# A change to a kernel

A Trainium2 kernel in Tile for eight cores. Each change is traced through the code before it is run; then its result is given, and at the end why.

## The inputs

From the reference program:

~~~python
kernel_name = 'mk_seq_postln_d2_jaxref_r8_9cd775'
~~~

The reference program's inputs, by name, type and shape, before any split over the cores:

~~~text
L0_attn_x: bfloat16 [1, 2048, 128]
L0_attn_Q_w: bfloat16 [16, 128, 64]
L0_attn_Q_b: bfloat16 [16, 64]
L0_attn_K_w: bfloat16 [16, 128, 64]
L0_attn_K_b: bfloat16 [16, 64]
L0_attn_V_w: bfloat16 [16, 128, 64]
L0_attn_V_b: bfloat16 [16, 64]
L0_attn_O_w: bfloat16 [16, 64, 128]
L0_attn_O_b: bfloat16 [128]
L0_ffn_w1_w: bfloat16 [512, 128]
L0_ffn_w1_s: bfloat16 [512]
L0_ffn_w2_w: bfloat16 [512, 128]
L0_ffn_w2_s: bfloat16 [512]
L0_ffn_h1_w: bfloat16 [512, 512]
L0_ffn_h1_s: bfloat16 [512]
L0_ffn_h2_w: bfloat16 [512, 512]
L0_ffn_h2_s: bfloat16 [512]
L0_ffn_w3_w: bfloat16 [128, 512]
L0_ffn_w3_s: bfloat16 [128]
L1_attn_wq: bfloat16 [128, 128]
L1_attn_bq: bfloat16 [128]
L1_attn_wk: bfloat16 [128, 128]
L1_attn_bk: bfloat16 [128]
L1_attn_wv: bfloat16 [128, 128]
L1_attn_bv: bfloat16 [128]
L1_attn_wo: bfloat16 [128, 128]
L1_attn_bo: bfloat16 [128]
L1_attn_wfq: bfloat16 [128, 128]
L1_attn_bfq: bfloat16 [128]
L1_attn_wfg: bfloat16 [128, 128]
L1_attn_bfg: bfloat16 [128]
L1_attn_up: bfloat16 [16, 1, 8]
L1_attn_uz: bfloat16 [16, 1, 8]
L1_ffn_W: bfloat16 [128, 128]
L1_ffn_b: bfloat16 [128]
L1_ffn_lora_down: bfloat16 [4, 100]
L1_ffn_lora_up: bfloat16 [50, 4]
L1_ffn_down_aux: bfloat16 [100, 128]
L1_ffn_up_aux: bfloat16 [128, 50]
~~~

## The kernel

This version passes the check below. Parts that the changes do not touch are left out, as marked.

~~~python
import ml_dtypes
import numpy as np
import concourse.bass as bass
from concourse import mybir
DT = mybir.dt
ACT = mybir.ActivationFunctionType
ALU = mybir.AluOpType
AX = mybir.AxisListType
F32, BF, F16, F32R, I32 = DT.float32, DT.bfloat16, DT.float16, DT.float32r, DT.int32
ET = mybir.EngineType
NLE = "natural_log_exp_and_others"
EPS = 1e-5
NCB = 128 + 128 + 256 + 128 + 16
def input_shard_spec():
    return {}
def _consts():
    p = np.arange(128)
    ident = np.eye(128, dtype=np.float32)
    step = (np.arange(128)[None, :] - p[:, None] >= 0).astype(np.float32)
    half = np.zeros((128, 2, 128), np.float32)
    half[:, 0, :64] = 1
    half[:, 1, 64:] = 1
    cen = ident - 1.0 / 128
    blk = (p[:, None] // 8 == np.arange(16)[None, :]).astype(np.float32)
    cb = np.concatenate([ident, step, half.reshape(128, 256), cen, blk], axis=1)
    j = (8 * np.arange(256)[None, :] + np.arange(8)[:, None]).reshape(-1)
    jc = j - 1024
    jl = jc & 7
    jh = jc - jl
    sq = jc.astype(np.int64) ** 2
    s2 = (sq >> 12) << 12
    s1 = ((sq >> 4) & 255) << 4
    s0 = sq & 15
    one = np.ones_like(jc)
    jf = np.stack([-s2, -s1, -s0, jh, jl, -one] * 3 + [one]).astype(np.float32)
    sel = np.zeros((19, 4, 32), np.float32)
    for i in range(18):
        sel[i, :, 8 + i] = 1
    sel = np.repeat(sel.reshape(19, 1, 128), 4, axis=1).reshape(19, 512)
    rid = (8 * (128 * np.arange(2)[None, None, :] + p[None, :, None]) + np.arange(8)[:, None, None]).astype(np.float32)
    b16 = lambda a: np.ascontiguousarray(a).astype(ml_dtypes.bfloat16)
    return b16(cb), b16(jf), b16(sel), np.ascontiguousarray(rid)
def kernel(tc, ins, outs):
    nc = tc.nc
    groups = [list(range(8))]
    cb_d, jf_d, sel_d, rid_d = (
        nc.inline_tensor(a, name=n) for a, n in zip(_consts(), ("c_big", "c_jf", "c_sel", "c_rid"))
    )
    x_d = ins["L0_attn_x"][0]
    out_d = outs[0][0]
    wp = tc.alloc_tile_pool(name="w", bufs=1)
    PSUM = bass.MemoryType.PSUM
    psS = tc.alloc_tile_pool(name="psS", bufs=2, space=PSUM)
    psX = tc.alloc_tile_pool(name="psX", bufs=1, space=PSUM)
    psM = [tc.alloc_tile_pool(name=f"psM{i}", bufs=1, space=PSUM) for i in range(2)]
    sp0 = tc.alloc_tile_pool(name="l0s", bufs=1)
    def T(shape, dt, name, pool=None, **kw):
        return (pool or wp).tile(list(shape), dt, name=name, **kw)
    V, S, G, P, Y = nc.vector, nc.scalar, nc.gpsimd, nc.tensor, nc.sync
    MM = lambda o, l, r, st=True, sp=True: P.matmul(o, l, r, start=st, stop=sp)
    def slot():
        return psS.tile([128, 2, 512], F32, name="st")
    def slotx():
        return psX.tile([128, 2, 512], F32, name="px")
    cnt = [0]
    def bank(dt=F32, i=None):
        if i is None:
            i = cnt[0] % 2
            cnt[0] += 1
        return psM[i].tile([128, 512 if dt == F32 else 1024], dt, name=f"bank{i}", tag=f"bank{i}")
# ... lines 71 to 73 left out
    cb = T([128, NCB], BF, "cb")
# ... lines 75 to 78 left out
    ow = T([128, 8, 128], BF, "ow", sp0)
    xT = T([128, 1, 2048], BF, "xT")
    xk = T([128, 16, 128], BF, "xk")
    NB = 22
# ... lines 83 to 87 left out
    S.dma_start(out=cb[:, 0:128], in_=cb_d[:, 0:128])
# ... lines 89 to 92 left out
    S.dma_start(out=kw[:, 0:4], in_=hv("L0_attn_K_w")[:, 0:4])
    Y.dma_start(out=qw[:, 0:4], in_=hv("L0_attn_Q_w")[:, 0:4])
    S.dma_start(out=brow[0:8], in_=r2("L0_attn_Q_b"))
    Y.dma_start_transpose(out=xT[:], in_=x_d)
    Y.dma_start(out=cb[:, 128:NCB], in_=cb_d[:, 128:NCB])
    Y.dma_start(out=xk[:], in_=xkv)
    Y.dma_start(out=kw[:, 4:16], in_=hv("L0_attn_K_w")[:, 4:16])
    Y.dma_start(out=qw[:, 4:16], in_=hv("L0_attn_Q_w")[:, 4:16])
    Y.dma_start(out=vw[:], in_=hv("L0_attn_V_w"))
    Y.dma_start(out=ow[:], in_=ins["L0_attn_O_w"].rearrange("(g a) d m -> (a d) g m", a=2))
    Y.dma_start(out=brow[8:16], in_=r2("L0_attn_V_b"))
    for i, n in enumerate(("bq", "bv", "bfq", "bfg")):
        Y.dma_start(out=brow[16 + i : 17 + i], in_=rowv("L1_attn_" + n))
    for i, n in enumerate(("up", "uz")):
        Y.dma_start(out=brow[20 + i : 21 + i], in_=ins["L1_attn_" + n].rearrange("h o d -> o (h d)"))
    r1 = T([1, 4, 128], BF, "r1")
    for i, n in enumerate(("L1_attn_bq", "L1_attn_bo", "L1_ffn_b", "L0_attn_O_b")):
        Y.dma_start(out=r1[:, i], in_=rowv(n))
# ... lines 111 to 114 left out
    w3t = T([128, 4, 128], BF, "w3t", sp0)
    sb = T([128, 4, 512], BF, "sb", sp0)
    sb3 = T([128, 128], BF, "sb3", sp0)
    for i, n in enumerate(("w1", "w2", "h1", "h2")):
        Y.dma_start(out=sb[:, i], in_=ins[f"L0_ffn_{n}_s"][None, :].broadcast_to([128, 512]))
    Y.dma_start(out=sb3[:], in_=ins["L0_ffn_w3_s"][None, :].broadcast_to([128, 128]))
    wqt = T([128, 1, 128], BF, "wqt", sp0)
    for n, t in (("w1", w1t), ("w2", w2t), ("h1", h1t), ("h2", h2t), ("w3", w3t)):
        Y.dma_start_transpose(out=t[:], in_=ins[f"L0_ffn_{n}_w"][:, :])
    Y.dma_start_transpose(out=wqt[:], in_=ins["L1_attn_wq"][:, :])
    wl = T([128, 7, 128], BF, "wl")
    for i, n in enumerate(("attn_wq", "attn_wk", "attn_wv", "attn_wfq", "attn_wfg", "ffn_W", "attn_wo")):
        Y.dma_start(out=wl[:, i], in_=ins["L1_" + n][:, :])
    wop = T([128, 4, 128], BF, "wop", sp0)
    G.memset(wop[:].bitcast(F32), 0.0)
    wov = ins["L1_attn_wo"].rearrange("(g a d) m -> a d g m", a=4, d=8)
    for a in range(4):
        Y.dma_start(out=wop[32 * a : 32 * a + 8], in_=wov[a])
    jf = T([19, 2048], BF, "jf")
    sel = T([19, 4, 4, 32], BF, "sel")
    Y.dma_start(out=jf[:], in_=jf_d[:, :])
    Y.dma_start(out=sel[:], in_=sel_d[:, :].rearrange("i (g a d) -> i g a d", g=4, a=4))
    Y.dma_start(
        out=sel[18:19, :, :, 0:8], in_=ins["L1_attn_bk"].rearrange("(o g a d) -> o g a d", o=1, g=4, a=4)
    )
    dax = T([100, 128], BF, "dax", sp0)
    uax = T([128, 50], BF, "uax", sp0)
    ldn = T([4, 100], BF, "ldn", sp0)
    lup = T([50, 4], BF, "lup", sp0)
    Y.dma_start(out=dax[:], in_=ins["L1_ffn_down_aux"][:, :])
    Y.dma_start(out=uax[:], in_=ins["L1_ffn_up_aux"][:, :])
    Y.dma_start(out=ldn[:], in_=ins["L1_ffn_lora_down"][:, :])
    Y.dma_start(out=lup[:], in_=ins["L1_ffn_lora_up"][:, :])
    rid = T([128, 2], F32, "rid")
    Y.dma_start(out=rid[:], in_=rid_d[bass.ds(pid_s, 1)].rearrange("e p b -> (e p) b"))
    ident = cb[:, 0:128]
    half = cb[:, 256:512].rearrange("p (h c) -> p h c", h=2)
    cen = cb[:, 512:640]
    blk = cb[:, 640:656]
# ... lines 154 to 160 left out
    wkT = T([128, 8, 128], F32R, "wkT")
    def wk_transposes(lo, hi, eng):
        t = bank(BF)
        for g in range(lo, hi):
            P.transpose(t[:, 128 * (g - lo) : 128 * (g - lo) + 128], kw[:, 2 * g : 2 * g + 2].rearrange("p a d -> p (a d)"), ident)
        src = t[:, 0 : 128 * (hi - lo)].rearrange("p (g m) -> p g m", g=hi - lo)
        if eng is S:
            S.copy(wkT[:, lo:hi], src)
        else:
            V.tensor_copy(wkT[:, lo:hi], src)
# ... lines 171 to 177 left out
    def q_group(g):
        t = bank()
        for k in range(2):
            MM(t[:, 256 * k : 256 * k + 256], qw[:, 4 * g + 2 * k : 4 * g + 2 * k + 2].rearrange("p a d -> p (a d)"), xoT[:])
        for k in range(2):
            S.activation(
                qT[:, 2 * g + k], t[:, 256 * k : 256 * k + 256], ACT.Identity, bias=qb8[:, 2 * g + k : 2 * g + k + 1], scale=0.125
            )
    def y_group(g, par):
        t = bank()
        r = slice(64 * par, 64 * par + 64)
        for k in range(2):
            MM(t[:, 256 * k : 256 * k + 256], wkT[r, 2 * g + k], qT[r, 2 * g + k])
        V.tensor_copy(Yt[:, g, par::2], t[:].rearrange("p (k q) -> p k q", k=2))
    q_group(0)
    y_group(0, 0)
    y_group(0, 1)
    mask = T([128, 16], BF, "mask", sp0)
    V.tensor_copy(
        mask[:], cb[:, bass.ds(pid_v + 128, 128)].rearrange("p (t e) -> p t e", e=8)[:, :, 0]
    )
    ones_b = T([128, 256], BF, "ones_b", sp0)
# ... lines 200 to 209 left out
    G.memset(okl[:], 0.0)
    ok1 = T([128, 256], F32, "ok1")
    G.memset(ok1[:], 1.0)
    pairs = [(0,), (4, 12), (7, 9), (1, 15), (2, 14), (3, 13), (5, 11), (6, 10), (8,)]
    tiles = [(g, pr) for g in range(4) for pr in pairs]
    NT = len(tiles)
    stile, ptile, px, acc = {}, {}, {}, {}
    ABASE = (0, 256, 448, 560)
    AW = (256, 192, 112, 64)
    fresh = (0, 4, 9, 12)
    def segs(pr):
        off, res = 0, []
        for k in pr:
            n = 256 - 16 * k
            res.append((k, off, n))
            off += 2 * n
        return res, off
    def qk(i):
        g, pr = tiles[i]
        st = slot()
        stile[i] = st
        for k, off, n in segs(pr)[0]:
            for b in range(2):
                MM(
                    st[:, b, off : off + 2 * n].rearrange("p (h n) -> p h n", h=2),
                    xT[:, 0, 128 * k : 128 * k + 128],
                    Yt[:, g, 2 * b : 2 * b + 2, 16 * k : 256],
                )
    def ex(i):
        g, pr = tiles[i]
        sg, w = segs(pr)
        pt = sp0.tile([128, 2, 512], BF, name="pt", bufs=4)
        ptile[i] = pt
        S.activation(pt[:, :, 0:w], stile.pop(i)[:, :, 0:w], ACT.Exp)
        if g not in acc:
            acc[g] = sp0.tile([128, 4, 624], BF, name="acc", bufs=2)
        A = acc[g]
        for (k, off, n), e in zip(sg, (V, G)):
            v = pt[:, :, off : off + 2 * n].rearrange("p b (h n) -> p b h n", h=2)
            e.tensor_tensor(
                v[:, :, :, 0:16],
                v[:, :, :, 0:16],
                mask[:, None, None, :].broadcast_to([128, 2, 2, 16]),
                ALU.mult,
            )
        for k, off, n in sg:
            if k == 8:
                continue
            v = pt[:, :, off : off + 2 * n].rearrange("p b (h n) -> p b h n", h=2)
            jj = 2 if k == 9 else k // 4
            base = ABASE[jj] + AW[jj] - n
            av = A[:, :, base : base + n].rearrange("p (b h) n -> p b h n", b=2)
            if k in fresh:
                V.tensor_copy(av, v)
            else:
                V.tensor_tensor(av, av, v, ALU.add)
    lastpt = {}
    def av(i):
        g, pr = tiles[i]
        if g not in px:
            px[g] = slotx()
        pt = ptile.pop(i)
        if pr == (8,):
            lastpt[g] = pt
        for k, off, n in segs(pr)[0]:
            for b in range(2):
                MM(
                    px[g][:, b].rearrange("p (h n) -> p h n", h=2)[:, :, 16 * k : 256],
                    xk[:, k],
                    pt[:, b, off : off + 2 * n].rearrange("p (h n) -> p h n", h=2),
                    st=(k == 0),
                    sp=(k == 8),
                )
    pxs, rl, lnl = {}, {}, {}
    ctxT = T([128, 8, 256], F32R, "ctxT")
    def px_evac(g, engs):
        pxs[g] = sp0.tile([128, 4, 256], F32R, name="pxs", bufs=2)
        v = pxs[g][:].rearrange("p (b h) n -> p b (h n)", b=2)
        for b, e in enumerate(engs):
            (e.tensor_copy if e is V else e.copy)(v[:, b], px[g][:, b])
    def merge(g):
        A = acc[g]
        for jj in (2, 1, 0):
            o, o2, w2 = ABASE[jj], ABASE[jj + 1], AW[jj + 1]
            lo = o + AW[jj] - w2
            V.tensor_tensor(A[:, :, lo : lo + w2], A[:, :, lo : lo + w2], A[:, :, o2 : o2 + w2], ALU.add)
    def l_phase(g):
        A = acc[g]
        t = bank()
        tv = t[:].rearrange("p (k n) -> p k n", k=2)
        pv = lastpt[g][:, :, 0:256].rearrange("p b (h n) -> p b h n", h=2)
        for par in range(2):
            MM(tv, half[:, par], A[:, par::2, 0:256], st=(par == 0), sp=False)
        for par in range(2):
            MM(tv[:, :, 128:256], half[:, par], pv[:, :, par], st=False, sp=(par == 1))
        ln = lnl[g] = wp.tile([128, 512], F32, name="lnl", bufs=2)
        S.activation(ln[:], t[:], ACT.Ln)
        rl[g] = sp0.tile([128, 512], F32, name="rl", bufs=2)
        S.activation(rl[g][:], ln[:], ACT.Exp, scale=-1.0)
    def ln_check(g):
        tmp = wp.tile([128, 512], F32, name="lsq", bufs=1)
        G.tensor_tensor(tmp[:], lnl[g][:], lnl[g][:], ALU.mult)
        G.tensor_tensor(okl[:], okl[:], tmp[:], ALU.add)
    def ctx_phase(g, split=False):
        t = bank()
        for k in range(2):
            for par in range(2):
                MM(t[:, 256 * k : 256 * k + 256], vwp[:, 4 * g + 2 * k + par], pxs[g][:, 2 * k + par], st=(par == 0), sp=(par == 1))
        if split:
            for k in range(2):
                V.tensor_tensor(ctxT[:, 2 * g + k], t[:, 256 * k : 256 * k + 256], rl[g][:, 256 * k : 256 * k + 256], ALU.mult)
        else:
            V.tensor_tensor(ctxT[:, 2 * g : 2 * g + 2].rearrange("p k n -> p (k n)"), t[:], rl[g][:], ALU.mult)
    vwp = T([128, 16, 128], F32R, "vwp")
# ... lines 324 to 327 left out
    h2r = T([128, 4, 512], F32R, "h2r")
    w3s = T([128, 4, 128], F32, "w3s", sp0)
    w3r = T([128, 4, 128], F32R, "w3r")
    wor = T([128, 4, 128], F32R, "wor")
    va = T([128, 16, 16, 32], BF, "va")
    vap = va[:].rearrange("p a b c -> p (a b c)").bitcast(F32)
    zf = T([128, 8, 64], BF, "zf", sp0)
    wkp = T([128, 4, 4, 32], BF, "wkp")
    fq = T([128, 2, 16, 32], BF, "fq")
    wqb = T([128, 128], F32R, "wqb")
    bqr = T([1, 128], F32R, "bqr")
    def row_mean(name, src, n):
        m = T([src.shape[0], n], F32, name, sp0)
        V.tensor_reduce(m[:], src, axis=AX.X, op=ALU.add)
        V.tensor_scalar(m[:], m[:], 1.0 / 128, None, ALU.mult)
        return m
    mo, m3, mw = {}, {}, {}
    def p_v(par):
        G.tensor_copy(vwp[:, par::2, 64 * par : 64 * par + 64], vw[:, par::2])
        G.tensor_copy(vwp[:, par::2, 64 - 64 * par : 128 - 64 * par], zf[:])
    def p_ow(hf):
        r = slice(4 * hf, 4 * hf + 4)
        G.tensor_tensor(owr[:, r], ow[:, r], mo[0][:, r][:, :, None].broadcast_to([128, 4, 128]), ALU.subtract)
    def p_misc():
        G.memset(wkp[:].rearrange("p a b c -> p (a b c)").bitcast(F32), 0.0)
        G.tensor_copy(wkp[:, :, :, 0:8], wl[:, 1].rearrange("p (g a d) -> p g a d", g=4, a=4))
        G.memset(fq[:].rearrange("p a b c -> p (a b c)").bitcast(F32), 0.0)
        G.tensor_copy(wqb[:], wl[:, 0])
        G.tensor_copy(bqr[:], r1[:, 0])
    gprep = [lambda: G.memset(zf[:].rearrange("p a b -> p (a b)").bitcast(F32), 0.0), lambda: p_v(0), lambda: p_v(1)]
    gprep += [lambda: G.tensor_tensor(w1r[:], w1t[:, 0], sb[:, 0], ALU.mult)]
    gprep += [lambda: G.tensor_tensor(w2r[:], w2t[:, 0], sb[:, 1], ALU.mult)]
    gprep += [lambda: p_ow(0), lambda: p_ow(1)]
    for k in range(4):
        gprep.append(lambda k=k: G.tensor_tensor(h1r[:, k], h1t[:, k], sb[:, 2], ALU.mult))
    gprep += [lambda: G.tensor_tensor(w3s[:], w3t[:], sb3[:, None, :].broadcast_to([128, 4, 128]), ALU.mult)]
    for k in range(4):
        gprep.append(lambda k=k: G.tensor_tensor(h2r[:, k], h2t[:, k], sb[:, 3], ALU.mult))
    gprep += [lambda: G.tensor_tensor(w3r[:], w3s[:], m3[0][:, :, None].broadcast_to([128, 4, 128]), ALU.subtract)]
    gprep += [p_misc]
    for k in range(4):
        gprep.append(lambda k=k: G.memset(vap[:, 1024 * k : 1024 * k + 1024], 0.0))
    gprep += [lambda: G.memset(va[:, :, :, 8:9], 1.0)]
    gprep += [lambda: G.tensor_tensor(wor[:], wop[:], mw[0][:, :, None].broadcast_to([128, 4, 128]), ALU.subtract)]
    bcol = T([128, NB], F32, "bcol")
    bcol_r = T([128, 8], F32R, "bcol_r")
    bcb = T([128, 2], BF, "bcb")
    cr0 = T([1, 128], F32R, "cr0")
    rc = T([1, 4, 128], F32, "rc")
    wqfg = T([128, 2, 128], F32R, "wqfg")
    c1 = T([128, 1], F32, "c1")
    crow1 = T([1, 128], F32R, "crow1")
    wfT = T([128, 128], F32R, "wfT")
    bfr = T([1, 128], F32R, "bfr")
    upzB = T([128, 32], F32R, "upzB")
    Jf = T([128, 128], F32R, "Jf")
    def const0():
        t = bank(BF)
        P.transpose(t[:, 0:NB], brow[:], cb[0:NB, 0:NB])
        V.tensor_copy(bcol[:], t[:, 0:NB])
        V.tensor_copy(bcol_r[:], t[:, 8:16])
        V.tensor_copy(bcb[:], t[:, 16:18])
        m = row_mean("m_r1", r1[:], 4)
        V.tensor_tensor(rc[:], r1[:], m[:, :, None].broadcast_to([1, 4, 128]), ALU.subtract)
        V.tensor_copy(bfr[:], rc[:, 2])
        V.tensor_scalar(upzB[:, 0:16], blk, bcol[:, 20:21], None, ALU.mult)
        V.tensor_scalar(upzB[:, 16:32], blk, bcol[:, 21:22], None, ALU.mult)
        V.tensor_scalar(Jf[:], ident, 0.0, 1.0 / 128, ALU.mult, ALU.add)
    def const1():
        t = bank()
        for g in range(8):
            MM(t[0:1, 0:128], bcol_r[:, g : g + 1], owr[:, g], st=(g == 0), sp=(g == 7))
        V.tensor_tensor(cr0[:], t[0:1, 0:128], rc[:, 3], ALU.add)
    def prep_l1_a():
        t = bank()
        rhs = wl[:, 3:5].rearrange("p a m -> p (a m)")
        MM(t[:, 0:256], wqt[:, 0], rhs)
        MM(t[:, 256:257], wl[:, 3], bcb[:, 0:1], st=True, sp=False)
        MM(t[:, 256:257], wl[:, 4], bcb[:, 0:1], st=False, sp=True)
        MM(t[0:1, 384:512], bcb[:, 1:2], wl[:, 6])
        V.tensor_copy(wqfg[:].rearrange("p a m -> p (a m)"), t[:, 0:256])
        ca = T([128, 1], F32, "ca")
        V.tensor_tensor(ca[:], bcol[:, 18:19], bcol[:, 19:20], ALU.add)
        V.tensor_tensor(c1[:], t[:, 256:257], ca[:], ALU.add)
        cd = T([1, 128], F32, "cd")
        V.tensor_tensor(cd[:], t[0:1, 384:512], r1[:, 1], ALU.add)
        m = row_mean("m_cd", cd[:], 1)
        V.tensor_scalar(crow1[:], cd[:], m[:, 0:1], None, ALU.subtract)
    def prep_l1_b():
        ldT = T([100, 4], BF, "ldT", sp0)
        uaT = T([50, 128], BF, "uaT", sp0)
        t = bank(BF)
        P.transpose(t[0:100, 0:4], ldn[:], cb[0:4, 0:4])
        P.transpose(t[0:50, 128:256], uax[:], ident)
        V.tensor_copy(ldT[:], t[0:100, 0:4])
        V.tensor_copy(uaT[:], t[0:50, 128:256])
        t = bank()
        MM(t[0:4, 0:128], ldT[:], dax[:])
        MM(t[0:4, 128:256], lup[:], uaT[:])
        t12 = T([4, 256], BF, "t12", sp0)
        V.tensor_copy(t12[:], t[0:4, 0:256])
        t = bank()
        MM(t[:, 0:128], wl[:, 5], ident, st=True, sp=False)
        MM(t[:, 0:128], ident, ident, st=False, sp=False)
        MM(t[:, 0:128], t12[:, 0:128], t12[:, 128:256], st=False, sp=True)
        m = row_mean("m_wf", t[:, 0:128], 1)
        V.tensor_scalar(wfT[:], t[:, 0:128], m[:, 0:1], None, ALU.subtract)
    qk(0)
    qk(1)
    for i in range(NT + 1):
        g = i // 9
        s = i % 9
        if i < NT:
            ex(i)
        if i + 2 < NT:
            qk(i + 2)
        if i > 0:
            av(i - 1)
        if s == 0 and g > 0:
            px_evac(g - 1, (V, S) if g < 4 else (V, V))
            l_phase(g - 1)
        if i == NT:
            break
        if s == 7:
            merge(g)
        if s == 3 and g > 0:
            ln_check(g - 1)
        if g < 3:
            if g == 0 and s == 0:
                wk_transposes(2, 8, V)
            if s == 3:
                q_group(g + 1)
            if s == 4:
                y_group(g + 1, 0)
            if s == 5:
                y_group(g + 1, 1)
        if s == 2 and g > 0:
            ctx_phase(g - 1)
        if i >= 1 and gprep:
            gprep.pop(0)()
        if g == 0 and s == 4:
            mo[0] = row_mean("m_ow", ow[:], 8)
        if g == 1 and s == 3:
            m3[0] = row_mean("m_w3", w3s[:], 4)
        if g == 1 and s == 6:
            const0()
        if g == 2 and s == 4:
            mw[0] = row_mean("m_wo", wop[:], 4)
        if g == 2 and s == 6:
            const1()
        if g == 2 and s == 7:
            prep_l1_a()
        if g == 3 and s == 3:
            prep_l1_b()
    while gprep:
        gprep.pop(0)()
    ln_check(3)
    def o_proj(first):
        d = slot()[:, 0, 0:256]
        MM(d, cen, xoT[:], st=True, sp=False)
        MM(d, cr0[:], ones_r[:], st=False, sp=False)
        for g in range(6):
            MM(d, owr[:, g], ctxT[:, g], st=False, sp=False)
        if first:
            ctx_phase(3, split=True)
        for g in (6, 7):
            MM(d, owr[:, g], ctxT[:, g], st=False, sp=(g == 7))
        return d
    d_first = o_proj(True)
    sp0.release()
    sm = tc.alloc_tile_pool(name="sm", bufs=1)
    x2T = T([128, 256], F32R, "x2T")
    pay = T([128, 258], F16, "pay")
    def rstd(d, nm, sq_eng):
        sq = T([128, 256], F32R, "sq", sm)
        if sq_eng is S:
# ... lines 504 to 515 left out
    def mid(first):
# ... lines 517 to 531 left out
                c = 2 * k + o
                MM(fb[:, k, 256 * o : 256 * o + 256], w2r[:, 128 * c : 128 * c + 128], x1T[:])
            V.tensor_tensor(f2(hh, k), fb[:, k], f2(sa, k), ALU.mult)
        d2 = bank()
        dd = d2[:, 0:256]
        src = hh
        for li, wr in enumerate((h1r, h2r)):
            fc = slot()
            dst = T([128, 4, 256], F32R, f"hx{li}", sm)
            def hm(c, k):
                MM(fc[:, c // 2, 256 * (c % 2) : 256 * (c % 2) + 256], wr[:, k, 128 * c : 128 * c + 128], src[:, k], st=(k == 0), sp=(k == 3))
# ... lines 543 to 560 left out
    def unsafe_flag(ok, name):
        m = T([128, 1], F32, name + "m")
        V.tensor_reduce(m[:], ok[:], axis=AX.X, op=ALU.min)
        t = bank()
        MM(t[0:1, 0:1], m[:], ones_c[:])
        f = T([1, 1], I32, name + "f")
        V.tensor_scalar(f[:], t[0:1, 0:1], 127.5, None, ALU.is_lt)
        return nc.values_load(f[0:1, 0:1], min_val=0, max_val=1)
    def soft_rows(st, pn, sm_pool, src=None):
        mx = T([128, 2], F32, "fmx", sm_pool)
        for i in range(2):
            V.tensor_reduce(mx[:, i : i + 1], st[i], axis=AX.XY, op=ALU.max)
        nm = T([128, 1], F32, "fnm", sm_pool)
# ... lines 574 to 583 left out
    def to_keys(pn, sm_pool):
        pk = T([128, 16, 128], BF, "fpk", sm_pool)
        for q4 in range(2):
            t = bank(BF)
            for k in range(8):
                P.transpose(t[:, 128 * k : 128 * k + 128], pn[:, 8 * q4 + k], ident)
            V.tensor_copy(pk[:, 8 * q4 : 8 * q4 + 8], t[:].rearrange("p (k n) -> p k n", k=8))
        return pk
    def l0_exact():
        fb = tc.alloc_tile_pool(name="fb0", bufs=1)
# ... lines 594 to 634 left out
    xg = T([128, 8, 258], F16, "xg")
    with tc.collective(replica_groups=groups, shared_outs=[xg[:]], sems=1) as cc:
        (recv,) = cc.sems
        inc = cc.remote_dma_broadcast_einops(xg[:].bitcast(DT.int16), pay[:].bitcast(DT.int16), remote_sem=recv, repeat="R p f -> S p R f")
        cc.wait_inc(recv, inc, acquire=[xg[:]])
    S.preload_act_table(ACT.Tanh)
    cq = bank(i=0)
    mp = bank(i=1)
    MM(cq[:, 0:256], wqfg[:, 0], x2T[:])
    for b in range(2):
# ... lines 645 to 647 left out
        V.tensor_scalar(
            fq[:, b, :, 0:8], o.rearrange("p (h d) -> p h d", h=16), float(1 / np.sqrt(8.0)), None, ALU.mult
        )
    sl = tc.alloc_tile_pool(name="sl1", bufs=1)
    fk = T([128, 4, 8, 256], BF, "fk", sl)
    def kfeat_mm(g, c, t):
        tv = t.rearrange("p (r n) -> p r n", r=2)
        MM(tv, wkp[:, g].rearrange("p a d -> p (a d)"), xg[:, 2 * c : 2 * c + 2, 0:256], st=True, sp=False)
        MM(t, sel[:, g].rearrange("p a d -> p (a d)"), jf[:, 512 * c : 512 * c + 512], st=False, sp=True)
    def kfeat(g, c):
        t = bank(i=1)
        kfeat_mm(g, c, t[:])
        V.tensor_copy(fk[:, g, 2 * c : 2 * c + 2], t[:].rearrange("p (r n) -> p r n", r=2))
    def kfeat2(g, c2, t):
        for c in range(2):
            kfeat_mm(g, 2 * c2 + c, t[:, c])
        S.copy(fk[:, g, 4 * c2 : 4 * c2 + 4].rearrange("p r n -> p (r n)"), t[:].rearrange("p r n -> p (r n)"))
    def vproj2(c2, t):
        for u in range(8):
            s = 8 * c2 + u
            MM(t[:, u // 4, 128 * (u % 4) : 128 * (u % 4) + 128], xg[:, s // 2, 128 * (s % 2) : 128 * (s % 2) + 128], wl[:, 2])
        S.copy(
            va[:, 8 * c2 : 8 * c2 + 8, :, 0:8],
            t[:].rearrange("p a n -> p (a n)").rearrange("p (u h d) -> p u h d", u=8, h=16),
        )
# ... lines 673 to 677 left out
    tb = T([128, 1], F32, "tb")
    V.scalar_tensor_tensor(tb[:], mp[:, 0:1], 1.0 / 2048, c1[:], ALU.mult, ALU.add)
    cT = T([128, 256], F32R, "cT")
    S.activation(cT[:], cq[:, 0:256], ACT.Tanh, bias=tb[:])
    kt0 = slot()
    kfeat_mm(0, 0, kt0[:, 0])
    for b in range(2):
        MM(mp[:, 64 + 32 * b : 96 + 32 * b], cT[:, 128 * b : 128 * b + 128], upzB[:])
    ez = T([128, 2, 2, 16], F32, "ez")
    S.activation(ez[:], mp[:, 64:128].rearrange("p (b i h) -> p i b h", b=2, i=2), ACT.Exp, scale=-1.0)
    ezv = ez[:].rearrange("p i b h -> p i (b h)")
    fx = T([128, 6, 32], F32, "fx")
    S.activation(
        fx[:, 0:3], ezv[:, 1:2].broadcast_to([128, 3, 32]), ACT.Square, scale=float(np.sqrt(2.0) / 2048.0), bias=c2048[:]
    )
    kfeat_mm(0, 1, kt0[:, 1])
    S.copy(fk[:, 0, 0:4].rearrange("p r n -> p (r n)"), kt0[:].rearrange("p r n -> p (r n)"))
    kfeat2(0, 1, slot())
    vproj2(0, slotx())
    vproj2(1, slot())
    one = T([128, 32], F32, "one")
# ... lines 699 to 730 left out
        if g == 0:
            V.tensor_copy(fqT[:, 0], t[:, 0:256])
    V.tensor_copy(fqT[:, 1:4], t[:, 256:1024].rearrange("p (g n) -> p g n", g=3))
    t1 = [(g, hp, kp) for g in range(4) for kp in range(8) for hp in range(2)]
    N1 = len(t1)
    st1, pt1, lb1 = {}, {}, {}
    def qk1(i):
        g, hp, kp = t1[i]
        st = slotx() if i % 3 == 2 else slot()
        st1[i] = st
        for u in range(2):
            for a in range(2):
                h = 2 * hp + a
                r = slice(32 * h, 32 * h + 32)
                MM(st[:, a, 256 * u : 256 * u + 256], fk[r, g, kp, 128 * u : 128 * u + 128], fqT[r, g])
    def ex1(i):
        pt = sl.tile([128, 2, 512], BF, name="pt1", bufs=3)
        pt1[i] = pt
        S.activation(pt[:], st1.pop(i)[:], ACT.Exp)
    o1b = bank(i=0)
    def o1(g):
        return o1b[:, 256 * (g % 2) : 256 * (g % 2) + 256]
    def av1(i):
        g, hp, kp = t1[i]
        pt = pt1.pop(i)
        for u in range(2):
            for a in range(2):
                h = 2 * hp + a
                s = 2 * kp + u
                MM(
                    o1(g)[32 * h : 32 * h + 32],
                    va[:, s, 4 * g + h],
                    pt[:, a, 256 * u : 256 * u + 256],
                    st=(s == 0),
                    sp=(s == 15),
                )
    cn = T([128, 4, 256], F32R, "cn")
    def norm1(g, last=False):
        lb = T([128, 256], F32, "lb1", sl, bufs=2)
        V.stream_shuffle(lb[:], o1(g), [8] * 32)
        rb = T([128, 256], F32, "rb1", sl, bufs=2)
        if last:
            ll = T([128, 256], F32, "ll1", sl)
            S.activation(ll[:], lb[:], ACT.Ln)
            S.activation(rb[:], ll[:], ACT.Exp, scale=-1.0)
        else:
            V.reciprocal(rb[:], lb[:])
        V.tensor_tensor(cn[:, g], o1(g), rb[:], ALU.mult)
        tmp = T([128, 256], F32, "rchk", sl)
        V.tensor_scalar(tmp[:], lb[:], 1e30, 1e-20, ALU.min, ALU.max)
        V.tensor_tensor(tmp[:], tmp[:], lb[:], ALU.is_equal)
        V.tensor_tensor(ok1[:], ok1[:], tmp[:], ALU.mult)
    qk1(0)
    qk1(1)
    for i in range(N1):
        g, hp, kp = t1[i]
        ex1(i)
        if i + 2 < N1:
            qk1(i + 2)
        if i >= 1:
            av1(i - 1)
            if t1[i - 1][1:] == (1, 7):
                norm1(t1[i - 1][0])
        if g < 3 and kp >= 2 and hp == 0 and kp < 6:
            kfeat(g + 1, kp - 2)
    av1(N1 - 1)
    S.preload_act_table_set(NLE)
    norm1(3, last=True)
    y4 = T([128, 2, 128], BF, "y4")
    ci2 = T([128, 128], F32R, "ci2")
    V.tensor_copy(ci2[:], cen)
    def tail(first):
        d3 = bank(i=1)[:, 0:256]
        MM(d3, ci2[:], x2T[:], st=True, sp=False)
# ... lines 805 to 825 left out
    def l1_exact():
        fb = tc.alloc_tile_pool(name="fb1", bufs=1)
# ... lines 828 to 860 left out
~~~

## The check

Each version is built for the chip and then run in the instruction-level simulator with its race detector on. The run must end, and the outputs must be finite and agree with the reference within bounds. A version can fail by a data race, a semaphore race, a deadlock, NaN or inf, wrong values, a read of memory that it has not written, or a refusal by the build. The simulator fills memory that was never written with NaN and refuses most reads of bytes that still belong to an earlier tile. Tile gives a tile its slot at its first write; tiles of one tag take their slots in the order in which the code first writes them, while other ready work may be reordered; a deadlock over slots is found when the kernel is built.

## Change 1, to the kernel above

~~~diff
--- before.py
+++ after.py
@@ -32,20 +32,14 @@
     s1 = ((sq >> 4) & 255) << 4
     s0 = sq & 15
     one = np.ones_like(jc)
-    jf = np.stack([-s2, -s1, -s0, jh, jl, -one] * 3 + [one]).astype(np.float32)
-    sel = np.zeros((19, 4, 32), np.float32)
-    for i in range(18):
-        sel[i, :, 8 + i] = 1
-    sel = np.repeat(sel.reshape(19, 1, 128), 4, axis=1).reshape(19, 512)
+    jf = np.stack([-s2, -s1, -s0, jh, jl, -one] * 3).astype(np.float32)
     rid = (8 * (128 * np.arange(2)[None, None, :] + p[None, :, None]) + np.arange(8)[:, None, None]).astype(np.float32)
     b16 = lambda a: np.ascontiguousarray(a).astype(ml_dtypes.bfloat16)
-    return b16(cb), b16(jf), b16(sel), np.ascontiguousarray(rid)
+    return b16(cb), b16(jf), np.ascontiguousarray(rid)
 def kernel(tc, ins, outs):
     nc = tc.nc
     groups = [list(range(8))]
-    cb_d, jf_d, sel_d, rid_d = (
-        nc.inline_tensor(a, name=n) for a, n in zip(_consts(), ("c_big", "c_jf", "c_sel", "c_rid"))
-    )
+    cb_d, jf_d, rid_d = (nc.inline_tensor(a, name=n) for a, n in zip(_consts(), ("c_big", "c_jf", "c_rid")))
     x_d = ins["L0_attn_x"][0]
     out_d = outs[0][0]
     wp = tc.alloc_tile_pool(name="w", bufs=1)
@@ -118,29 +112,29 @@
     for i, n in enumerate(("w1", "w2", "h1", "h2")):
         Y.dma_start(out=sb[:, i], in_=ins[f"L0_ffn_{n}_s"][None, :].broadcast_to([128, 512]))
     Y.dma_start(out=sb3[:], in_=ins["L0_ffn_w3_s"][None, :].broadcast_to([128, 128]))
-    wqt = T([128, 1, 128], BF, "wqt", sp0)
+    wqt = T([128, 1, 128], BF, "wqt")
     for n, t in (("w1", w1t), ("w2", w2t), ("h1", h1t), ("h2", h2t), ("w3", w3t)):
         Y.dma_start_transpose(out=t[:], in_=ins[f"L0_ffn_{n}_w"][:, :])
     Y.dma_start_transpose(out=wqt[:], in_=ins["L1_attn_wq"][:, :])
     wl = T([128, 7, 128], BF, "wl")
     for i, n in enumerate(("attn_wq", "attn_wk", "attn_wv", "attn_wfq", "attn_wfg", "ffn_W", "attn_wo")):
         Y.dma_start(out=wl[:, i], in_=ins["L1_" + n][:, :])
-    wop = T([128, 4, 128], BF, "wop", sp0)
+    wop = T([128, 4, 128], BF, "wop")
     G.memset(wop[:].bitcast(F32), 0.0)
     wov = ins["L1_attn_wo"].rearrange("(g a d) m -> a d g m", a=4, d=8)
     for a in range(4):
         Y.dma_start(out=wop[32 * a : 32 * a + 8], in_=wov[a])
-    jf = T([19, 2048], BF, "jf")
-    sel = T([19, 4, 4, 32], BF, "sel")
-    Y.dma_start(out=jf[:], in_=jf_d[:, :])
-    Y.dma_start(out=sel[:], in_=sel_d[:, :].rearrange("i (g a d) -> i g a d", g=4, a=4))
-    Y.dma_start(
-        out=sel[18:19, :, :, 0:8], in_=ins["L1_attn_bk"].rearrange("(o g a d) -> o g a d", o=1, g=4, a=4)
-    )
-    dax = T([100, 128], BF, "dax", sp0)
-    uax = T([128, 50], BF, "uax", sp0)
-    ldn = T([4, 100], BF, "ldn", sp0)
-    lup = T([50, 4], BF, "lup", sp0)
+    cj = T([128, 2048], BF, "cj")
+    G.memset(cj[:].bitcast(F32), 0.0)
+    for a in range(4):
+        Y.dma_start(out=cj[32 * a + 8 : 32 * a + 26], in_=jf_d[:, :])
+    bkr = T([4, 4, 32], BF, "bkr", sp0)
+    G.memset(bkr[:], 0.0)
+    Y.dma_start(out=bkr[:, :, 0:8], in_=ins["L1_attn_bk"].rearrange("(g a d) -> g a d", g=4, a=4))
+    dax = T([100, 128], BF, "dax")
+    uax = T([128, 50], BF, "uax")
+    ldn = T([4, 100], BF, "ldn")
+    lup = T([50, 4], BF, "lup")
     Y.dma_start(out=dax[:], in_=ins["L1_ffn_down_aux"][:, :])
     Y.dma_start(out=uax[:], in_=ins["L1_ffn_up_aux"][:, :])
     Y.dma_start(out=ldn[:], in_=ins["L1_ffn_lora_down"][:, :])
@@ -179,6 +173,7 @@
         t = bank()
         for k in range(2):
             MM(t[:, 256 * k : 256 * k + 256], qw[:, 4 * g + 2 * k : 4 * g + 2 * k + 2].rearrange("p a d -> p (a d)"), xoT[:])
+        yield
         for k in range(2):
             S.activation(
                 qT[:, 2 * g + k], t[:, 256 * k : 256 * k + 256], ACT.Identity, bias=qb8[:, 2 * g + k : 2 * g + k + 1], scale=0.125
@@ -188,10 +183,14 @@
         r = slice(64 * par, 64 * par + 64)
         for k in range(2):
             MM(t[:, 256 * k : 256 * k + 256], wkT[r, 2 * g + k], qT[r, 2 * g + k])
+        yield
         V.tensor_copy(Yt[:, g, par::2], t[:].rearrange("p (k q) -> p k q", k=2))
-    q_group(0)
-    y_group(0, 0)
-    y_group(0, 1)
+    def now(gen):
+        for _ in gen:
+            pass
+    now(q_group(0))
+    now(y_group(0, 0))
+    now(y_group(0, 1))
     mask = T([128, 16], BF, "mask", sp0)
     V.tensor_copy(
         mask[:], cb[:, bass.ds(pid_v + 128, 128)].rearrange("p (t e) -> p t e", e=8)[:, :, 0]
@@ -210,6 +209,15 @@
     G.memset(okl[:], 0.0)
     ok1 = T([128, 256], F32, "ok1")
     G.memset(ok1[:], 1.0)
+    zf = T([128, 8, 64], BF, "zf", sp0)
+    wkp = T([128, 4, 4, 32], BF, "wkp")
+    fq = T([128, 2, 16, 32], BF, "fq")
+    va = T([128, 16, 16, 32], BF, "va")
+    G.memset(zf[:].rearrange("p a b -> p (a b)").bitcast(F32), 0.0)
+    G.memset(wkp[:].rearrange("p a b c -> p (a b c)").bitcast(F32), 0.0)
+    G.memset(fq[:].rearrange("p a b c -> p (a b c)").bitcast(F32), 0.0)
+    G.memset(va[:].rearrange("p a b c -> p (a b c)").bitcast(F32), 0.0)
+    G.memset(va[:, :, :, 8:9], 1.0)
     pairs = [(0,), (4, 12), (7, 9), (1, 15), (2, 14), (3, 13), (5, 11), (6, 10), (8,)]
     tiles = [(g, pr) for g in range(4) for pr in pairs]
     NT = len(tiles)
@@ -243,7 +251,6 @@
         S.activation(pt[:, :, 0:w], stile.pop(i)[:, :, 0:w], ACT.Exp)
         if g not in acc:
             acc[g] = sp0.tile([128, 4, 624], BF, name="acc", bufs=2)
-        A = acc[g]
         for (k, off, n), e in zip(sg, (V, G)):
             v = pt[:, :, off : off + 2 * n].rearrange("p b (h n) -> p b h n", h=2)
             e.tensor_tensor(
@@ -252,7 +259,10 @@
                 mask[:, None, None, :].broadcast_to([128, 2, 2, 16]),
                 ALU.mult,
             )
-        for k, off, n in sg:
+    def adds(i):
+        g, pr = tiles[i]
+        A, pt = acc[g], ptile[i]
+        for k, off, n in segs(pr)[0]:
             if k == 8:
                 continue
             v = pt[:, :, off : off + 2 * n].rearrange("p b (h n) -> p b h n", h=2)
@@ -287,12 +297,11 @@
         v = pxs[g][:].rearrange("p (b h) n -> p b (h n)", b=2)
         for b, e in enumerate(engs):
             (e.tensor_copy if e is V else e.copy)(v[:, b], px[g][:, b])
-    def merge(g):
+    def merge(g, jj):
         A = acc[g]
-        for jj in (2, 1, 0):
-            o, o2, w2 = ABASE[jj], ABASE[jj + 1], AW[jj + 1]
-            lo = o + AW[jj] - w2
-            V.tensor_tensor(A[:, :, lo : lo + w2], A[:, :, lo : lo + w2], A[:, :, o2 : o2 + w2], ALU.add)
+        o, o2, w2 = ABASE[jj], ABASE[jj + 1], AW[jj + 1]
+        lo = o + AW[jj] - w2
+        V.tensor_tensor(A[:, :, lo : lo + w2], A[:, :, lo : lo + w2], A[:, :, o2 : o2 + w2], ALU.add)
     def l_phase(g):
         A = acc[g]
         t = bank()
@@ -302,6 +311,7 @@
             MM(tv, half[:, par], A[:, par::2, 0:256], st=(par == 0), sp=False)
         for par in range(2):
             MM(tv[:, :, 128:256], half[:, par], pv[:, :, par], st=False, sp=(par == 1))
+        yield
         ln = lnl[g] = wp.tile([128, 512], F32, name="lnl", bufs=2)
         S.activation(ln[:], t[:], ACT.Ln)
         rl[g] = sp0.tile([128, 512], F32, name="rl", bufs=2)
@@ -315,6 +325,7 @@
         for k in range(2):
             for par in range(2):
                 MM(t[:, 256 * k : 256 * k + 256], vwp[:, 4 * g + 2 * k + par], pxs[g][:, 2 * k + par], st=(par == 0), sp=(par == 1))
+        yield
         if split:
             for k in range(2):
                 V.tensor_tensor(ctxT[:, 2 * g + k], t[:, 256 * k : 256 * k + 256], rl[g][:, 256 * k : 256 * k + 256], ALU.mult)
@@ -329,15 +340,10 @@
     w3s = T([128, 4, 128], F32, "w3s", sp0)
     w3r = T([128, 4, 128], F32R, "w3r")
     wor = T([128, 4, 128], F32R, "wor")
-    va = T([128, 16, 16, 32], BF, "va")
-    vap = va[:].rearrange("p a b c -> p (a b c)").bitcast(F32)
-    zf = T([128, 8, 64], BF, "zf", sp0)
-    wkp = T([128, 4, 4, 32], BF, "wkp")
-    fq = T([128, 2, 16, 32], BF, "fq")
     wqb = T([128, 128], F32R, "wqb")
     bqr = T([1, 128], F32R, "bqr")
     def row_mean(name, src, n):
-        m = T([src.shape[0], n], F32, name, sp0)
+        m = T([src.shape[0], n], F32, name)
         V.tensor_reduce(m[:], src, axis=AX.X, op=ALU.add)
         V.tensor_scalar(m[:], m[:], 1.0 / 128, None, ALU.mult)
         return m
@@ -349,31 +355,25 @@
         r = slice(4 * hf, 4 * hf + 4)
         G.tensor_tensor(owr[:, r], ow[:, r], mo[0][:, r][:, :, None].broadcast_to([128, 4, 128]), ALU.subtract)
     def p_misc():
-        G.memset(wkp[:].rearrange("p a b c -> p (a b c)").bitcast(F32), 0.0)
         G.tensor_copy(wkp[:, :, :, 0:8], wl[:, 1].rearrange("p (g a d) -> p g a d", g=4, a=4))
-        G.memset(fq[:].rearrange("p a b c -> p (a b c)").bitcast(F32), 0.0)
         G.tensor_copy(wqb[:], wl[:, 0])
         G.tensor_copy(bqr[:], r1[:, 0])
-    gprep = [lambda: G.memset(zf[:].rearrange("p a b -> p (a b)").bitcast(F32), 0.0), lambda: p_v(0), lambda: p_v(1)]
+    gprep = [lambda: p_v(0), lambda: p_v(1)]
     gprep += [lambda: G.tensor_tensor(w1r[:], w1t[:, 0], sb[:, 0], ALU.mult)]
     gprep += [lambda: G.tensor_tensor(w2r[:], w2t[:, 0], sb[:, 1], ALU.mult)]
-    gprep += [lambda: p_ow(0), lambda: p_ow(1)]
+    gprep += [lambda: G.tensor_tensor(w3s[:], w3t[:], sb3[:, None, :].broadcast_to([128, 4, 128]), ALU.mult)]
     for k in range(4):
         gprep.append(lambda k=k: G.tensor_tensor(h1r[:, k], h1t[:, k], sb[:, 2], ALU.mult))
-    gprep += [lambda: G.tensor_tensor(w3s[:], w3t[:], sb3[:, None, :].broadcast_to([128, 4, 128]), ALU.mult)]
+    gprep += [lambda: p_ow(0), lambda: p_ow(1)]
     for k in range(4):
         gprep.append(lambda k=k: G.tensor_tensor(h2r[:, k], h2t[:, k], sb[:, 3], ALU.mult))
     gprep += [lambda: G.tensor_tensor(w3r[:], w3s[:], m3[0][:, :, None].broadcast_to([128, 4, 128]), ALU.subtract)]
     gprep += [p_misc]
-    for k in range(4):
-        gprep.append(lambda k=k: G.memset(vap[:, 1024 * k : 1024 * k + 1024], 0.0))
-    gprep += [lambda: G.memset(va[:, :, :, 8:9], 1.0)]
-    gprep += [lambda: G.tensor_tensor(wor[:], wop[:], mw[0][:, :, None].broadcast_to([128, 4, 128]), ALU.subtract)]
     bcol = T([128, NB], F32, "bcol")
+    bkc = T([128, 4], F32, "bkc")
     bcol_r = T([128, 8], F32R, "bcol_r")
     bcb = T([128, 2], BF, "bcb")
     cr0 = T([1, 128], F32R, "cr0")
-    rc = T([1, 4, 128], F32, "rc")
     wqfg = T([128, 2, 128], F32R, "wqfg")
     c1 = T([128, 1], F32, "c1")
     crow1 = T([1, 128], F32R, "crow1")
@@ -384,21 +384,37 @@
     def const0():
         t = bank(BF)
         P.transpose(t[:, 0:NB], brow[:], cb[0:NB, 0:NB])
+        P.transpose(t[:, 32:36], bkr[:].rearrange("g a e -> g (a e)"), cb[0:4, 0:4])
+        yield
         V.tensor_copy(bcol[:], t[:, 0:NB])
-        V.tensor_copy(bcol_r[:], t[:, 8:16])
-        V.tensor_copy(bcb[:], t[:, 16:18])
-        m = row_mean("m_r1", r1[:], 4)
-        V.tensor_tensor(rc[:], r1[:], m[:, :, None].broadcast_to([1, 4, 128]), ALU.subtract)
-        V.tensor_copy(bfr[:], rc[:, 2])
-        V.tensor_scalar(upzB[:, 0:16], blk, bcol[:, 20:21], None, ALU.mult)
-        V.tensor_scalar(upzB[:, 16:32], blk, bcol[:, 21:22], None, ALU.mult)
+        V.tensor_copy(bkc[:], t[:, 32:36])
+    def const0b():
+        yield
+        V.tensor_copy(bcol_r[:], bcol[:, 8:16])
+        V.tensor_copy(bcb[:], bcol[:, 16:18])
         V.tensor_scalar(Jf[:], ident, 0.0, 1.0 / 128, ALU.mult, ALU.add)
+    def center(dst, src, nm):
+        m = row_mean("m_" + nm, src, 1)
+        V.tensor_scalar(dst, src, m[:, 0:1], None, ALU.subtract)
+    obc = T([1, 128], F32, "obc")
+    def const0c():
+        yield
+        center(obc[:], r1[:, 3], "ob")
     def const1():
         t = bank()
         for g in range(8):
             MM(t[0:1, 0:128], bcol_r[:, g : g + 1], owr[:, g], st=(g == 0), sp=(g == 7))
-        V.tensor_tensor(cr0[:], t[0:1, 0:128], rc[:, 3], ALU.add)
+        yield
+        V.tensor_tensor(cr0[:], t[0:1, 0:128], obc[:], ALU.add)
+    def mean_part(m, src, lo, hi, last):
+        yield
+        V.tensor_reduce(m[:, lo:hi], src[:, lo:hi], axis=AX.X, op=ALU.add)
+        if last:
+            V.tensor_scalar(m[:], m[:], 1.0 / 128, None, ALU.mult)
     def prep_l1_a():
+        center(bfr[:], r1[:, 2], "bf")
+        V.tensor_scalar(upzB[:, 0:16], blk, bcol[:, 20:21], None, ALU.mult)
+        V.tensor_scalar(upzB[:, 16:32], blk, bcol[:, 21:22], None, ALU.mult)
         t = bank()
         rhs = wl[:, 3:5].rearrange("p a m -> p (a m)")
         MM(t[:, 0:256], wqt[:, 0], rhs)
@@ -411,11 +427,12 @@
         V.tensor_tensor(c1[:], t[:, 256:257], ca[:], ALU.add)
         cd = T([1, 128], F32, "cd")
         V.tensor_tensor(cd[:], t[0:1, 384:512], r1[:, 1], ALU.add)
-        m = row_mean("m_cd", cd[:], 1)
-        V.tensor_scalar(crow1[:], cd[:], m[:, 0:1], None, ALU.subtract)
+        center(crow1[:], cd[:], "cd")
+        m = row_mean("m_wo", wop[:], 4)
+        G.tensor_tensor(wor[:], wop[:], m[:, :, None].broadcast_to([128, 4, 128]), ALU.subtract)
     def prep_l1_b():
-        ldT = T([100, 4], BF, "ldT", sp0)
-        uaT = T([50, 128], BF, "uaT", sp0)
+        ldT = T([100, 4], BF, "ldT")
+        uaT = T([50, 128], BF, "uaT")
         t = bank(BF)
         P.transpose(t[0:100, 0:4], ldn[:], cb[0:4, 0:4])
         P.transpose(t[0:50, 128:256], uax[:], ident)
@@ -424,7 +441,7 @@
         t = bank()
         MM(t[0:4, 0:128], ldT[:], dax[:])
         MM(t[0:4, 128:256], lup[:], uaT[:])
-        t12 = T([4, 256], BF, "t12", sp0)
+        t12 = T([4, 256], BF, "t12")
         V.tensor_copy(t12[:], t[0:4, 0:256])
         t = bank()
         MM(t[:, 0:128], wl[:, 5], ident, st=True, sp=False)
@@ -432,53 +449,66 @@
         MM(t[:, 0:128], t12[:, 0:128], t12[:, 128:256], st=False, sp=True)
         m = row_mean("m_wf", t[:, 0:128], 1)
         V.tensor_scalar(wfT[:], t[:, 0:128], m[:, 0:1], None, ALU.subtract)
+    mo[0] = T([128, 8], F32, "m_ow")
+    m3[0] = T([128, 4], F32, "m_w3")
+    vprep = {
+        (0, 6): lambda: mean_part(mo[0], ow, 0, 2, False),
+        (0, 7): lambda: mean_part(mo[0], ow, 2, 4, False),
+        (0, 8): lambda: mean_part(mo[0], ow, 4, 6, False),
+        (1, 3): lambda: mean_part(mo[0], ow, 6, 8, True),
+        (1, 6): lambda: const0(),
+        (1, 7): lambda: const0b(),
+        (1, 8): lambda: const0c(),
+        (2, 3): lambda: mean_part(m3[0], w3s, 0, 2, False),
+        (2, 6): lambda: mean_part(m3[0], w3s, 2, 4, True),
+        (2, 8): lambda: const1(),
+    }
+    pend = []
     qk(0)
     qk(1)
-    for i in range(NT + 1):
-        g = i // 9
-        s = i % 9
-        if i < NT:
-            ex(i)
+    for i in range(NT):
+        g, s = i // 9, i % 9
+        ex(i)
+        for a in pend:
+            now(a)
+        pend = []
         if i + 2 < NT:
             qk(i + 2)
         if i > 0:
             av(i - 1)
+        aux = None
         if s == 0 and g > 0:
-            px_evac(g - 1, (V, S) if g < 4 else (V, V))
-            l_phase(g - 1)
-        if i == NT:
-            break
-        if s == 7:
-            merge(g)
-        if s == 3 and g > 0:
-            ln_check(g - 1)
+            px_evac(g - 1, (V, S))
+            aux = l_phase(g - 1)
+        if s == 1 and g > 0:
+            aux = ctx_phase(g - 1)
         if g < 3:
             if g == 0 and s == 0:
                 wk_transposes(2, 8, V)
-            if s == 3:
-                q_group(g + 1)
+            if s == 2:
+                aux = q_group(g + 1)
             if s == 4:
-                y_group(g + 1, 0)
+                aux = y_group(g + 1, 0)
             if s == 5:
-                y_group(g + 1, 1)
-        if s == 2 and g > 0:
-            ctx_phase(g - 1)
-        if i >= 1 and gprep:
+                aux = y_group(g + 1, 1)
+        if (g, s) in vprep:
+            aux = vprep[(g, s)]()
+        if aux is not None:
+            next(aux)
+            pend.append(aux)
+        adds(i)
+        if s == 6:
+            merge(g, 2)
+        if s == 7:
+            merge(g, 1)
+            merge(g, 0)
+        if s == 3 and g > 0:
+            ln_check(g - 1)
+        if i >= 8 and gprep:
             gprep.pop(0)()
-        if g == 0 and s == 4:
-            mo[0] = row_mean("m_ow", ow[:], 8)
-        if g == 1 and s == 3:
-            m3[0] = row_mean("m_w3", w3s[:], 4)
-        if g == 1 and s == 6:
-            const0()
-        if g == 2 and s == 4:
-            mw[0] = row_mean("m_wo", wop[:], 4)
-        if g == 2 and s == 6:
-            const1()
-        if g == 2 and s == 7:
-            prep_l1_a()
-        if g == 3 and s == 3:
-            prep_l1_b()
+    av(NT - 1)
+    px_evac(3, (V, V))
+    now(l_phase(3))
     while gprep:
         gprep.pop(0)()
     ln_check(3)
@@ -489,7 +519,7 @@
         for g in range(6):
             MM(d, owr[:, g], ctxT[:, g], st=False, sp=False)
         if first:
-            ctx_phase(3, split=True)
+            now(ctx_phase(3, split=True))
         for g in (6, 7):
             MM(d, owr[:, g], ctxT[:, g], st=False, sp=(g == 7))
         return d
@@ -532,6 +562,9 @@
                 c = 2 * k + o
                 MM(fb[:, k, 256 * o : 256 * o + 256], w2r[:, 128 * c : 128 * c + 128], x1T[:])
             V.tensor_tensor(f2(hh, k), fb[:, k], f2(sa, k), ALU.mult)
+        if first:
+            prep_l1_a()
+            prep_l1_b()
         d2 = bank()
         dd = d2[:, 0:256]
         src = hh
@@ -650,18 +683,27 @@
         )
     sl = tc.alloc_tile_pool(name="sl1", bufs=1)
     fk = T([128, 4, 8, 256], BF, "fk", sl)
-    def kfeat_mm(g, c, t):
+    def kfeat_mm(g, c, t, full):
         tv = t.rearrange("p (r n) -> p r n", r=2)
-        MM(tv, wkp[:, g].rearrange("p a d -> p (a d)"), xg[:, 2 * c : 2 * c + 2, 0:256], st=True, sp=False)
-        MM(t, sel[:, g].rearrange("p a d -> p (a d)"), jf[:, 512 * c : 512 * c + 512], st=False, sp=True)
+        MM(tv, wkp[:, g].rearrange("p a d -> p (a d)"), xg[:, 2 * c : 2 * c + 2, 0:256], st=True, sp=not full)
+        if full:
+            MM(t, ident, cj[:, 512 * c : 512 * c + 512], st=False, sp=True)
     def kfeat(g, c):
         t = bank(i=1)
-        kfeat_mm(g, c, t[:])
-        V.tensor_copy(fk[:, g, 2 * c : 2 * c + 2], t[:].rearrange("p (r n) -> p r n", r=2))
-    def kfeat2(g, c2, t):
+        kfeat_mm(g, c, t[:], False)
+        V.scalar_tensor_tensor(
+            fk[:, g, 2 * c : 2 * c + 2].rearrange("p r n -> p (r n)"), t[:], bkc[:, g : g + 1], cj[:, 512 * c : 512 * c + 512], ALU.add, ALU.add
+        )
+    def kfeat2(g, c2, t, mm=True):
         for c in range(2):
-            kfeat_mm(g, 2 * c2 + c, t[:, c])
-        S.copy(fk[:, g, 4 * c2 : 4 * c2 + 4].rearrange("p r n -> p (r n)"), t[:].rearrange("p r n -> p (r n)"))
+            if mm:
+                kfeat_mm(g, 2 * c2 + c, t[:, c], True)
+        S.activation(
+            fk[:, g, 4 * c2 : 4 * c2 + 4].rearrange("p r n -> p (r n)"),
+            t[:].rearrange("p r n -> p (r n)"),
+            ACT.Identity,
+            bias=bkc[:, g : g + 1],
+        )
     def vproj2(c2, t):
         for u in range(8):
             s = 8 * c2 + u
@@ -680,7 +722,7 @@
     cT = T([128, 256], F32R, "cT")
     S.activation(cT[:], cq[:, 0:256], ACT.Tanh, bias=tb[:])
     kt0 = slot()
-    kfeat_mm(0, 0, kt0[:, 0])
+    kfeat_mm(0, 0, kt0[:, 0], True)
     for b in range(2):
         MM(mp[:, 64 + 32 * b : 96 + 32 * b], cT[:, 128 * b : 128 * b + 128], upzB[:])
     ez = T([128, 2, 2, 16], F32, "ez")
@@ -690,8 +732,8 @@
     S.activation(
         fx[:, 0:3], ezv[:, 1:2].broadcast_to([128, 3, 32]), ACT.Square, scale=float(np.sqrt(2.0) / 2048.0), bias=c2048[:]
     )
-    kfeat_mm(0, 1, kt0[:, 1])
-    S.copy(fk[:, 0, 0:4].rearrange("p r n -> p (r n)"), kt0[:].rearrange("p r n -> p (r n)"))
+    kfeat_mm(0, 1, kt0[:, 1], True)
+    kfeat2(0, 0, kt0, False)
     kfeat2(0, 1, slot())
     vproj2(0, slotx())
     vproj2(1, slot())
@@ -731,11 +773,11 @@
         if g == 0:
             V.tensor_copy(fqT[:, 0], t[:, 0:256])
     V.tensor_copy(fqT[:, 1:4], t[:, 256:1024].rearrange("p (g n) -> p g n", g=3))
-    t1 = [(g, hp, kp) for g in range(4) for kp in range(8) for hp in range(2)]
+    t1 = [(g, kp, hp) for g in range(4) for kp in range(8) for hp in range(2)]
     N1 = len(t1)
     st1, pt1, lb1 = {}, {}, {}
     def qk1(i):
-        g, hp, kp = t1[i]
+        g, kp, hp = t1[i]
         st = slotx() if i % 3 == 2 else slot()
         st1[i] = st
         for u in range(2):
@@ -744,23 +786,24 @@
                 r = slice(32 * h, 32 * h + 32)
                 MM(st[:, a, 256 * u : 256 * u + 256], fk[r, g, kp, 128 * u : 128 * u + 128], fqT[r, g])
     def ex1(i):
-        pt = sl.tile([128, 2, 512], BF, name="pt1", bufs=3)
+        pt = sl.tile([128, 2, 512], BF, name="pt1", bufs=5)
         pt1[i] = pt
         S.activation(pt[:], st1.pop(i)[:], ACT.Exp)
     o1b = bank(i=0)
     def o1(g):
         return o1b[:, 256 * (g % 2) : 256 * (g % 2) + 256]
     def av1(i):
-        g, hp, kp = t1[i]
-        pt = pt1.pop(i)
+        g, kp, hp = t1[i]
+        if hp == 0:
+            return
+        pts = [pt1.pop(i - 1), pt1.pop(i)]
         for u in range(2):
-            for a in range(2):
-                h = 2 * hp + a
+            for h in range(4):
                 s = 2 * kp + u
                 MM(
                     o1(g)[32 * h : 32 * h + 32],
                     va[:, s, 4 * g + h],
-                    pt[:, a, 256 * u : 256 * u + 256],
+                    pts[h // 2][:, h % 2, 256 * u : 256 * u + 256],
                     st=(s == 0),
                     sp=(s == 15),
                 )
@@ -783,16 +826,17 @@
     qk1(0)
     qk1(1)
     for i in range(N1):
-        g, hp, kp = t1[i]
+        g, kp, hp = t1[i]
+        s = 2 * kp + hp
         ex1(i)
         if i + 2 < N1:
             qk1(i + 2)
         if i >= 1:
             av1(i - 1)
-            if t1[i - 1][1:] == (1, 7):
-                norm1(t1[i - 1][0])
-        if g < 3 and kp >= 2 and hp == 0 and kp < 6:
-            kfeat(g + 1, kp - 2)
+            if s == 0:
+                norm1(g - 1)
+        if g < 3 and s in (3, 6, 9, 12):
+            kfeat(g + 1, s // 3 - 1)
     av1(N1 - 1)
     S.preload_act_table_set(NLE)
     norm1(3, last=True)
~~~

### Trace

1. The hunks in order.
   - `_consts`: `jf` drops to 18 rows and `sel` goes.
   - `wqt`, `wop`, `dax`, `uax`, `ldn`, `lup` move from `sp0` to `wp`. `cj` [128, 2048] and `bkr` [4, 4, 32] are new.
   - `q_group`, `y_group`, `l_phase`, `ctx_phase` become generators (banks psM0/psM1), with `now` to drain them.
   - The memsets of `zf`, `wkp`, `fq`, `va` move earlier.
   - `ex` is split into `ex` and `adds`; `merge` takes `jj`.
   - `row_mean` now allocates in `wp`. `gprep` is reordered and shortened.
   - `const0` is split and gains `bkc`; `rc` gives way to `obc`.
   - `mean_part` and `vprep` fill `mo[0]` and `m3[0]` in pieces. The main loop starts `gprep` at i=8 and defers tails through `pend`.
   - `prep_l1_a` and `prep_l1_b` move into `mid(first)`.
   - `kfeat_mm`, `kfeat`, `kfeat2` use `cj` and `bkc`. `t1` has its tuple fields reordered to (g, kp, hp), `pt1` has 5 buffers, `av1` works on pairs.

2. Does the key encoding survive? Before, rows 0..17 went to columns 8..25 of each 32-block, and row 18 (ones) carried the bias into columns 0..7. Now `cj[32 * a + 8 : 32 * a + 26]` holds the 18 rows, 18 partitions each, over a zeroed tile. `MM(t, ident, cj[...])` yields `cj` itself. `bkr` transposed gives `bkc[32a+e, g]`, zero for e ≥ 8. The transpose goes to `t[:, 32:36]`, bf16, byte 64, an even count of 4, so each pair fills an aligned word; columns 0..21 are untouched. The values agree.

3. Are the operands of `kfeat` legal? `V.scalar_tensor_tensor` has one PSUM input `t`, one SBUF tensor `cj`, and an F32 [128, 1] scalar `bkc`. The Trainium skill's PSUM page allows at most one PSUM tensor input on VectorE. `cj` and `bkc` both start at partition 0. In `kfeat2`, ScalarE takes a per-partition bias. Without `full`, the single matmul has st=True, sp=True. Nothing wrong here.

4. Is every `fk` block written before its reads? s in (3, 6, 9, 12) gives c = 0, 1, 2, 3, so blocks 0..7 of group g+1 are filled by s=12, ahead of the lookahead `qk1` at s=14. Group 0 comes from `kfeat2(0, 0, kt0, False)` and `kfeat2(0, 1, slot())`.

5. Does `av1` lose a tile? Even i returns with its tile left in `pt1`; odd i pops both. At loop i=2, `av1(1)` pops 0 and 1; three tiles are live, below 5. At i=63 `av1(62)` returns, then `av1(63)` pops 62 and 63. `norm1(0)` runs at i=16, after `av1(15)`. The four heads use four quadrants of the bank, and group g+1 starts only after group g stopped, so its first matmul clears no open sum.

6. Do `adds` and `merge` keep the sums? `adds(i)` reads `ptile[i]` before `av(i)` pops it in the next trip. `merge(g, 2)` at s=6 needs k = 12..15, finished at s=5. k=10 arrives at s=7 in jj=2, and `merge(g, 1)` follows `adds` in that trip; then `merge(g, 0)`. k=8 goes through `lastpt`. The result is the same sum.

7. Do the deferred tails hang or overwrite one another? Aux at s = 0, 1, 2, 4, 5 never meets the `vprep` keys at s = 3, 6, 7, 8. Each tail runs after `ex` of the next trip, before another bank is asked for. `l_phase(0)` starts at i=9, and `rl[0]` is written at i=10; `ctx_phase(0)` starts at i=10, after `p_v` at i=8 and 9, and reads `rl[0]` at i=11. No cycle appears.

8. Are the preparations after `sp0.release()` safe? `prep_l1_a` and `prep_l1_b` read `wqt`, `wop`, `dax`, `uax`, `ldn`, `lup`, all now in `wp`; `ldT`, `uaT`, `t12` and the means are in `wp` too. The rest of `mid` is left out. `bkr` stays in `sp0` and is last read by `const0` at i=15, before release.

9. Now `gprep` against the means. After the reorder the entries are: `p_v` 0, 1; `w1r` 2; `w2r` 3; `w3s` 4; `h1r` 5..8; `p_ow` 9, 10; `h2r` 11..14; `w3r` 15; `p_misc` 16. `if i >= 8 and gprep` pops one per trip, so entry n runs at i = 8 + n.
   - `mo[0]`: `(1, 3)` is i=12. `mean_part` yields before its reduce, so the last reduce and scaling run at i=13. `p_ow(0)` is at i=17. In time.
   - `w3s` is written at i=12, ahead of its first reduce.

10. Is `m3[0]` complete when `w3r` reads it? `(2, 3)` is i=21: `next(aux)` only reaches the `yield`, and the reduce of columns 0:2 runs at i=22 in `for a in pend`. `(2, 6)` is i=24: the reduce of columns 2:4 and the scaling by 1/128 run at i=25. `w3r` is entry 15, so i = 23:
    `G.tensor_tensor(w3r[:], w3s[:], m3[0][:, :, None].broadcast_to([128, 4, 128]), ALU.subtract)`.
    It reads all four columns two trips before columns 2:4 are written.

11. Could something else have filled those columns, or could scheduling help? `m3[0] = T([128, 4], F32, "m_w3")` is a fresh `wp` tile with bufs=1 and no memset; its only writers are the two `mean_part` calls. Its slot comes with the i=22 write of columns 0:2. Dependencies follow code order: the i=25 write comes after the i=23 read and must wait for it. So no schedule makes the columns written in time, and no race is created, since the order is enforced the wrong way round.

12. What follows from that read? Columns 2:4 hold the simulator's NaN fill, so `w3r[:, 2:4]` becomes NaN; columns 0:2 are an unscaled sum, 128 times the mean, so `w3r[:, 0:2]` is wrong as well.

13. The rest: `const1` starts at i=26, after `p_ow(1)` at i=18, `bcol_r` at i=17 and `obc` at i=18. Its tail runs at i=27, and nothing is pending after the last trip.

14. Weighing: one certain fault, on every schedule: `w3r` reads half of `m3[0]` before anything has written it. NaN and wrong values are its consequences and come later. The forecast is a read of never-written memory, with NaN as the nearest other way of reporting it.

Verdict before the run: it reads memory that it has not written, or goes out of bounds (chance of passing: 3 in 100).

### Result

The version read memory that it had not written, or went out of bounds.

~~~text
concourse.bass_interp.WorkerFailure: Worker process crashed during simulation: 1 (exit code 1), 2 (exit code 1), 3 (exit code 1), 4 (exit code 1), 5 (exit code 1), 6 (exit code 1), 7 (exit code 1), 8 (exit code 1)
Worker 1 raised RuntimeError: Attempt to read data for sbuf tensor m_w3_284 (id: 76) accessed memory that's partially uninitialized
(The other workers' errors are in this exception's `raised`, and on stderr.)
~~~

## Trying a fix

Step 10 found this fault: the message's `m_w3_284`, reported partially uninitialized by worker 1, is `m3[0]`. At i=23 `w3r` reads its four columns; only 0:2 exist, while 2:4 and the scaling come at i=25. One complete `mean_part` at `(2, 3)` supplies both at i=22.

~~~diff
--- before.py
+++ after.py
@@ -460,6 +460,5 @@
         (1, 7): lambda: const0b(),
         (1, 8): lambda: const0c(),
-        (2, 3): lambda: mean_part(m3[0], w3s, 0, 2, False),
-        (2, 6): lambda: mean_part(m3[0], w3s, 2, 4, True),
+        (2, 3): lambda: mean_part(m3[0], w3s, 0, 4, True),
         (2, 8): lambda: const1(),
     }
~~~

`w3s` is written at i=12, the whole reduce and scaling are traced at i=22, and `w3r` reads at i=23, so the read depends on complete, scaled columns. The patch adds no tile, bank or semaphore. `mo[0]` is already complete at i=13, before `p_ow` at i=17. The remaining risk is a later fault hidden by this stop, likely around the left-out part of `mid` or the new key features; the printed lines show none. Chance of passing: 87 in 100.

The patched version passed the check.

The passing run confirms that one `mean_part` over columns 0:4 at `(2, 3)` completes `m3[0]` before `w3r` reads it; the patched version was not run on a chip. The patch cures the fault. It gives up the split of this one reduction into two pieces. Keeping both pieces and tracing `w3r` after the tail at i = 25 is another place to mend, which no run tested.

## Why change 1 failed

The deciding rule, no read of unwritten bytes, comes from the message and the check; the order comes from the code, since Tile orders conflicting accesses to a tile as they are traced. Before the change, `row_mean` filled and scaled `m3[0]` in one call at i = 12, after `w3s` in that trip, and `w3r` followed at i = 17. A chip would be harmed: `w3r` would subtract stale bytes in two columns and an unscaled sum in the other two.

The trace in hindsight. The forecast before the run was right. Steps 9, 10 and 11 decided it and hold: the entry count, the trips of both tails, and the exclusion of another writer. The NaN and wrong values of step 12 were not seen in a run, since the read was refused first. Step 8 rested partly on the left-out lines of `mid`, and said so. The patched version shows that the remaining changes, among them `cj`, `bkc`, the paired `av1` and the move past `sp0.release()`, hold together under the check. No second fault showed.

To carry over. When preparation work is split into pieces with a `yield` and spread over loop trips, compute for each consumer the trip in which it is traced and the trip in which the last piece's tail, not its start, writes the operand.
